# A change to a kernel

A Trainium2 kernel in raw Bass. Each change is traced through the code before it is run; then its result is given, and at the end why.

## The inputs

The reference program's inputs, by name, type and shape:

~~~text
x: float32 [8, 512, 256]
ctx_1024: float32 [8, 1601, 256]
L0_attn_Wq: float32 [256, 256]
L0_attn_bq: float32 [256]
L0_attn_Wk: float32 [256, 256]
L0_attn_bk: float32 [256]
L0_attn_Wv: float32 [256, 256]
L0_attn_bv: float32 [256]
L0_attn_Wo: float32 [256, 256]
L0_attn_bo: float32 [256]
L0_attn_rel_k: float32 [41, 16]
L0_attn_rel_v: float32 [41, 16]
L0_xattn_wq: float32 [256, 1024]
L0_xattn_wk: float32 [256, 1024]
L0_xattn_wv: float32 [256, 1024]
L0_xattn_wo: float32 [1024, 256]
L0_xattn_bo: float32 [256]
L0_xattn_w1: float32 [256, 1024]
L0_xattn_b1: float32 [1024]
L0_xattn_w2: float32 [1024, 256]
L0_xattn_b2: float32 [256]
L0_xattn_ln1_g: float32 [256]
L0_xattn_ln1_b: float32 [256]
L0_xattn_ln2_g: float32 [256]
L0_xattn_ln2_b: float32 [256]
L0_ffn_w_gate: float32 [704, 256]
L0_ffn_w_up: float32 [704, 256]
L0_ffn_w_down: float32 [256, 704]
~~~

## The kernel

This version passes the check below. Parts that the changes do not touch are left out, as marked.

~~~python
import numpy as np
NB, S, E, H, HD = 8, 512, 256, 16, 16
T = S // 128
MAX_REL = 20
VD = HD + 1
EV = H * VD
BAND = 2 * MAX_REL
NREL = BAND + 1
PAD = MAX_REL
ROW = PAD + S + PAD
WIN = 128 + BAND
FAR = 128 + MAX_REL
NFAR = S - FAR
WP = WIN + NFAR
# ... lines 15 to 24 left out
FF = 704
NFF = (FF + 127) // 128
FLAST = FF - (NFF - 1) * 128
QB = 16
EPS = 1e-5
HG = 4
NG = H // HG
GR = 88
NGR = FF // GR
BIG = 3.0e38
BINADE, TO_ROUND = 0x40800000, 0x0B400000
ROUND = 1.5 * 2.0 ** 22
UNDER = 2.0 ** -24 - 1.0
ARENA = 26976
HC = H // 2
TAB0 = HC * NREL + 5 * 4 * VD + EV + 2 * E
START_MEMSETS = 3
# ... lines 42 to 48 stand in the diff
MP = NM // PASSES
FIRST = -6
MBANKS = (2, 3, 4, 5)
LOADS = ((0, 1), (1, 4), (4, 8), (8, 12), (12, 13))
EQ = HG * 128
SLOTS_AT = {("band", 0): (-6, -5), ("band", 1): (-4,), ("band", 2): (-3,), ("band", 3): (-2,),
            ("wo", 0): (-1,), ("wo", 1): (0,), ("wo", 2): (1,), ("wo", 3): (2,), "ln": (3, 4, 5, 6),
            ("x", -1): (7, 8, 9), ("x", 0): (10, 11, 12), ("x", 1): (13, 14), ("x", 2): (15, 16), ("x", 3): (17, 18),
            "yn": (19, 20, 21), ("h", 1): (22,), ("h", 3): (23,), ("h", 5): (24,), ("h", 7): (25,)}
SLOTS_Q = (0, 0, 0, 1, 1, 1, 2, 2)
NORM_AT = 5
LOADS_K = ((0, 3), (3, 6), (6, 8))
OWN = {"dve_start": 60, "dve_prep": 8, "dve_norm": 2, "dve_scale": 1, "dve_attn": 8, "dve_tail": 63,
       "pool_tail": 4}
def build(nc, bass, mybir, d, out):
# ... lines 64 to 68 left out
    with ctx:
# ... lines 70 to 72 left out
        def sem(name, start=1):
            made = ctx.enter_context(nc.semaphore(name))
            starts.append((made, start))
            return made
# ... lines 77 to 90 left out
        wgT, wuT, wdT = sb("wgT", [128, 2, FF]), sb("wuT", [128, 2, FF]), sb("wdT", [128, NFF, E])
# ... lines 92 to 99 left out
        am, qsc, qrc = (sb(n, [128, 2, FF // QB]) for n in ("am", "qsc", "qrc"))
# ... lines 101 to 103 left out
        arena = sb("arena", [128, ARENA])
        used = [0]
        def carve(n, shape, at=None):
            lo = used[0] if at is None else at
            used[0] = lo + n
            assert used[0] <= ARENA, used[0]
            v = arena[:, lo:lo + n]
            if len(shape) == 2:
                return v.rearrange("p (a b) -> p a b", a=shape[0])
            if len(shape) == 3:
                return v.rearrange("p (a b c) -> p a b c", a=shape[0], b=shape[1])
            return v
# ... lines 116 to 118 left out
        vcur_at = used[0]
        Vcur = carve(T * EV, (T, H, VD))
        ot_at = used[0]
        OT = carve(T * 512, (T, 512))
        far_at = used[0]
        Kfar = carve(H * NFAR // 2, (H * NFAR // 2,)).bitcast(bf16).rearrange("p (h s) -> p h s", h=H)
        band_at = used[0]
        Pband = carve(T * H * BAND, (T, H, BAND))
        only_attn = band_at + T * H * NREL + T * H
        Wz = carve(NFAR + 2 * HG * WP, (NFAR + 2 * HG * WP,), only_attn)
        Wn = Wz[:, NFAR:].rearrange("p (j c) -> p j c", c=WP)
# ... lines 130 to 137 left out
        ctx_at = used[0]
# ... lines 139 to 143 left out
        qparts, kparts = (carve(PARTS * 512, (PARTS * 512,), PARTS * 512 * i).bitcast(bf16)
                          .rearrange("p (i c s) -> p i c s", i=PARTS, c=2) for i in range(2))
        xnT, xn = carve(1024, (2, 512)), carve(1024, (T, E))
        assert used[0] <= H * S // 2 + H * 64
        QT, KT = (carve(1024, (2, S), ot_at + 1024 * i) for i in range(2))
        assert used[0] <= far_at
# ... lines 150 to 157 left out
        hT = carve(4096, (NF, 512), far_at)
        yr = carve(1024, (T, E))
        assert used[0] <= only_attn
        zf = carve(1024, (T, E), vcur_at)
        xq = zf
        gs = carve(2 * FF, (2, FF), only_attn)
        xqT = carve(1024, (2, 512))
        qv, qe = (carve(2 * FF, (2, FF)) for _ in range(2))
# ... lines 166 to 179 stand in the diff
        qw = carve(2 * FF, (2, FF))
        rel0 = carve(TAB0, (TAB0,))
        PS = ctx.enter_context(nc.psum_tensor("PS", [128, 8 * 512], f32))
        def bank(i, lo=0, hi=512, parts=128):
            return PS[0:parts, i * 512 + lo:i * 512 + hi]
        bias_scr, prob_scr, q_scr, k_scr, far_scr = d["bias_scr"], d["prob_scr"], d["q_scr"], d["k_scr"], d["far_scr"]
        waits_alone = sem("waits_alone")
        consts_loaded = sem("consts_loaded")
# ... lines 188 to 191 left out
        setup_pool = sem("setup_pool")
# ... lines 193 to 220 left out
        vcur_ready = sem("vcur_ready")
# ... lines 222 to 225 left out
        eb_stored = [sem(f"eb_stored{g}") for g in range(NG)]
# ... lines 227 to 241 left out
        gt_act = sem("gt_act")
        gt_dve = sem("gt_dve")
        kvt_psum = sem("kvt_psum")
        kvt_ready = sem("kvt_ready")
        m_psum = sem("m_psum")
        m_act = sem("m_act")
        part0_ready = sem("part0_ready")
# ... lines 249 to 254 stand in the diff
        scores_ready = sem("scores_ready")
        scores_biased = sem("scores_biased")
        margins_zero = sem("margins_zero")
        far_ready = sem("far_ready")
        far_part = sem("far_part")
        win_loaded = [sem("win_loaded0"), sem("win_loaded1")]
        probs_ready = sem("probs_ready")
# ... lines 262 to 301 left out
        quant_v = sem("quant_v")
# ... lines 303 to 306 left out
        xqT_psum = sem("xqT_psum")
# ... lines 308 to 313 left out
        dn_psum = sem("dn_psum")
        out_ready = sem("out_ready")
        out_stored = sem("out_stored")
        class Steps:
# ... lines 318 to 324 left out
            def close(self):
                assert self.n == OWN[self.name], (self.name, self.n)
# ... lines 327 to 332 left out
        def norm_stats(eng, st, srcs, var, lo=0, have_stats=False):
            hi = lo + len(srcs)
            for i, x in zip(range(lo, hi), srcs):
# ... lines 336 to 339 left out
            for i in range(lo, hi):
                st(eng.bn_aggr(mv[:, i, :], bnst[:, i, :]))
            eng.wait_ge(st.sem, st.all())
            eng.tensor_scalar(rstd[:, lo:hi], mv[:, lo:hi, 1], EPS, None, ALU.add).then_inc(var, 1)
        def norm_apply(eng, srcs, outs, done, inv, turn, lo=0):
            eng.wait_ge(inv, turn + 1)
            for i, (x, y) in enumerate(zip(srcs, outs)):
                eng.tensor_scalar(y, x, mv[:, lo + i, 0:1], rstd[:, lo + i:lo + i + 1], ALU.subtract, ALU.mult).then_inc(done, 1)
# ... lines 348 to 364 left out
        def quant_divide(eng, X, p, parts, n):
            eng.tensor_tensor(qv[0:parts, p, 0:n].rearrange("p (b c) -> p b c", c=QB),
                              X.rearrange("p (b c) -> p b c", c=QB), bcast(qrc[0:parts, p, 0:n // QB], QB),
                              ALU.mult).then_inc(quant_v, 1)
        def quant_round(eng, st, p, parts, n, k):
            v, e, q = qv[0:parts, p, 0:n], qe[0:parts, p, 0:n], qc[0:parts, p, 0:n]
            eng.wait_ge(quant_v, k + 2)
            st(eng.tensor_scalar(e.bitcast(i32), v.bitcast(i32), BINADE, TO_ROUND, ALU.bitwise_and, ALU.bitwise_or))
            eng.wait_ge(st.sem, st.all())
            st(eng.scalar_tensor_tensor(v, e, ROUND, v, ALU.max, ALU.add))
# ... lines 375 to 381 left out
        wjobs = [("g", GR, 2 * E, i) for i in range(NGR // 2)] + [("u", GR, 2 * E, i) for i in range(NGR // 2)] \
            + [("d", 128, FF, i) for i in range(2)]
        NQ0 = len(wjobs)
        XQ = 2
        NXQ = T // XQ
        TROOTS = 3 + NXQ
        QPB = NXQ + T
# ... lines 389 to 403 left out
        def all_slots(slot, nb):
            for i in range(FIRST, CSTEPS):
                slot(nb, i)
# ... lines 407 to 413 left out
        def _(sp):
# ... lines 415 to 430 left out
            def load_ctx(nb):
                for k, (lo, hi) in enumerate(LOADS):
                    if hi < CT:
                        src = d["ctx"][ds(nb, 1), lo * 128:hi * 128, :].rearrange("o (k p) e -> p (o k) e", p=128)
                        sp.dma_start(cn[:, lo:hi, :], src).then_inc(ctx_loaded[k], 16)
                    else:
                        src = d["ctx"][ds(nb, 1), lo * 128:CTX, :].rearrange("o p e -> (o p) e")
                        sp.dma_start(cn[0:CLAST, lo, :], src).then_inc(ctx_loaded[k], 16)
# ... lines 439 to 442 left out
            def load_q(nb, t, g):
                sp.dma_start(Qp[:, g * HG:(g + 1) * HG, :],
                             q_scr[:, g * HG:(g + 1) * HG, t * 128:(t + 1) * 128]).then_inc(q_loaded[g], 16)
            def heads_out(dst, slot, c):
                return dst[slot * HD:(slot + 1) * HD, c * HC:(c + 1) * HC, :].rearrange("d h s -> h d s")
            def store_eb(nb, t, g):
                sp.wait_ge(eb_ready, NG * (T * nb + t) + g + 2)
                sp.sem_inc(waits_alone, 1)
                sp.dma_start(bias_scr[t, g * HG:(g + 1) * HG].rearrange("h (p r) -> p h r", r=SKEW)[:, :, BAND:BAND + 128],
                             Eb[:, eb_slot(t, g), :, :]).then_inc(eb_stored[g], 16)
            def load_window(nb, t, g):
                m = (nb * T + t) * NG + g
# ... lines 455 to 462 left out
            def first_window(nb, g, done):
                sp.wait_ge(bias_stored, 16 * T * (nb + 1) + 1)
                sp.sem_inc(waits_alone, 1)
                sp.wait_ge(done, NQ0 + nb * QPB + 1)
                sp.sem_inc(waits_alone, 1)
                load_window(nb, 0, g)
            def prepare(nb):
# ... lines 470 to 472 left out
                sp.sem_inc(waits_alone, 1)
                for i in range(PARTS):
                    for c in range(2):
                        sp.dma_start(heads_out(k_scr, i, c), kparts[:, i, c, :]).then_inc(parts_stored, 16)
                sp.wait_ge(far_ready, 3 * (nb + 1) + 1)
                sp.sem_inc(waits_alone, 1)
                sp.wait_ge(far_part, 2 * (nb + 1) + 1)
# ... lines 480 to 493 stand in the diff
                sp.sem_inc(waits_alone, 1)
                for lo, hi in LOADS_K:
# ... lines 496 to 511 stand in the diff
                    sp.sem_inc(waits_alone, 1)
                    sp.dma_start(prob_scr[t, g * HG:(g + 1) * HG, 0:128 * WIN].rearrange("h (p r) -> p h r", r=WIN),
                                 P[:, (g % 2) * HG:(g % 2 + 1) * HG, t * 128:t * 128 + WIN]).then_inc(p_stored[g % 2], 16)
                def load_band(t, g):
                    sp.wait_ge(p_stored[g % 2], 16 * ((b * T + t) * 2 + g // 2 + 1) + 1)
                    sp.sem_inc(waits_alone, 1)
                    sp.dma_start(Pband[:, t, g * HG:(g + 1) * HG, :],
                                 prob_scr[t, g * HG:(g + 1) * HG, :].rearrange("h (p r) -> p h r", r=SKEW)[:, :, 0:BAND]).then_inc(band_loaded[t], 16)
                def attn_tile(t, last):
                    for g in range(NG):
                        if g + 2 < NG:
                            load_window(b, t, g + 2)
                        elif not last:
                            load_window(b, t + 1, g + 2 - NG)
                        if not last:
# ... lines 527 to 529 left out
                            store_eb(b, t + 1, g)
# ... lines 531 to 533 left out
                    load_band(t, NG - 1)
                for t in range(T):
                    attn_tile(t, t == T - 1)
                sp.wait_ge(pv_done, T * NG * (b + 1) + 1)
                sp.sem_inc(waits_alone, 1)
                sp.wait_ge(mass_ready, T * NG * (b + 1) + 1)
# ... lines 540 to 544 left out
                prepare(b + 1)
                def store_out(t):
                    sp.wait_ge(out_ready, T * b + t + 2)
                    sp.sem_inc(waits_alone, 1)
                    sp.dma_start(out[ds(b, 1), t * 128:(t + 1) * 128, :].rearrange("o p e -> (o p) e"),
                                 yout[:, t, :]).then_inc(out_stored, 16)
                store_out(0)
                first_window(b + 1, 0, quant_v)
# ... lines 553 to 558 stand in the diff
            for k in range(2):
                sp.wait_ge(win_loaded[k], 16 * (T * 2 * NB + 1) + 1)
            for g in range(NG):
                sp.wait_ge(q_loaded[g], 16 * (T * NB + 1) + 1)
        @block.gpsimd
        def _(pool):
            pool.memset(mhalf[:], -0.5).then_inc(setup_pool, 1)
            pool.memset(zeros[:], 0.0).then_inc(setup_pool, 1)
            pool.memset(arena[:, 0:H * SKEW], 0.0).then_inc(setup_pool, 1)
            pool.wait_ge(consts_loaded, 16 * 11 + 1)
            for k, (kind, parts, n, i) in enumerate(wjobs):
# ... lines 570 to 574 left out
            def slot(nb, s):
# ... lines 576 to 582 left out
            def add_bo(nb):
                pool.wait_ge(xn_ready, T * (nb + 1) + 1)
                pool.sem_inc(waits_alone, 1)
                pool.tensor_tensor(xin[:], xin[:], rows[:, V_BO:V_BO + 1, :].broadcast_to([128, T, E]), ALU.add)\
                    .then_inc(xb_ready, 1)
            def far_edge(nb, t, g):
                if t == 0 and g == 0:
                    pool.wait_ge(r_act, 2 * T * (nb + 1) + 1)
                    pool.sem_inc(waits_alone, 1)
                if t:
                    pool.wait_ge(eb_stored[(g + 2) % NG], 16 * (T * nb + t + (1 if g >= 2 else 0)) + 1)
                    pool.sem_inc(waits_alone, 1)
                pool.tensor_tensor(Eb[:, eb_slot(t, g), :, :], tail_mask[:].unsqueeze(1).broadcast_to([128, HG, 128]),
                                   bcast(Rb[:, t, g * HG:(g + 1) * HG, BAND], 128), ALU.mult).then_inc(eb_ready, 1)
            def key_rest(nb):
                pool.wait_ge(far_ready, 3 * nb + 2)
                pool.sem_inc(waits_alone, 1)
                pool.wait_ge(part0_ready, 2 * nb + 2)
                pool.sem_inc(waits_alone, 1)
                pool.tensor_tensor(Krest[:], KT[:], kparts[:, 0], ALU.subtract).then_inc(rest_ready, 1)
            def far_rest(nb):
                pool.wait_ge(far_part, 2 * nb + 2)
                pool.sem_inc(waits_alone, 1)
                pool.tensor_tensor(KfarT, KfarT, farparts[0], ALU.subtract).then_inc(far_ready, 1)
            def query_rest(nb):
                pool.wait_ge(part0_ready, 2 * nb + 3)
                pool.sem_inc(waits_alone, 1)
                pool.tensor_tensor(Qrest, QT[:], qparts[:, 0], ALU.subtract).then_inc(rest_ready, 1)
            def last_part(nb, i):
                parts, rest = ((kparts, Krest), (qparts, Qrest))[i]
                pool.wait_ge(part1_ready, 2 * nb + i + 2)
                pool.sem_inc(waits_alone, 1)
                pool.tensor_tensor(parts[:, 2], rest, parts[:, 1], ALU.subtract).then_inc(part2_ready, 1)
            def last_far(nb):
                pool.wait_ge(far_part, 2 * nb + 3)
                pool.sem_inc(waits_alone, 1)
                pool.wait_ge(m2_psum, T * nb + 1)
                pool.sem_inc(waits_alone, 1)
                pool.tensor_tensor(farparts[2], KfarT, farparts[1], ALU.subtract).then_inc(far_ready, 1)
            def margins(g):
                if g == 0:
                    pool.memset(Wz[:, 0:NFAR], 0.0).then_inc(margins_zero, 1)
                pool.memset(Wn[:, g * HG:(g + 1) * HG, WIN:WP], 0.0).then_inc(margins_zero, 1)
            def pads():
                pool.memset(P[:, :, 0:PAD], 0.0).then_inc(setup_pool, 1)
                pool.memset(P[:, :, PAD + S:ROW], 0.0).then_inc(setup_pool, 1)
            def values(nb):
                pool.wait_ge(v_ready, 2 * (nb + 1) + 1)
                pool.sem_inc(waits_alone, 1)
                pool.memset(Vcur[:, :, :, HD:VD].rearrange("p t h o -> p (t h) o"), 1.0).then_inc(vcur_ready, 1)
                pool.tensor_copy(Vcur[:, 0, :, 0:HD], V[:, 0, :].rearrange("p (h d) -> p h d", d=HD)).then_inc(vcur_ready, 1)
                for t in range(1, T):
                    pool.tensor_tensor(Vcur[:, t, :, 0:HD], V[:, t, :].rearrange("p (h d) -> p h d", d=HD),
                                       rows[:, V_EDGE, :].rearrange("p (h d) -> p h d", d=HD), ALU.add).then_inc(vcur_ready, 1)
            all_slots(slot, 0)
            root(pool, rstd[:, 0:T], x_var, x_rstd, 1)
            add_bo(0)
            key_rest(0)
            far_rest(0)
            last_part(0, 0)
            last_far(0)
            query_rest(0)
            last_part(0, 1)
            for g in range(NG):
                far_edge(0, 0, g)
            values(0)
            margins(0)
            margins(1)
            pads()
            with pool.Fori(0, NB) as b:
# ... lines 653 to 662 stand in the diff
                    pool.sem_inc(waits_alone, 1)
                    pool.tensor_tensor(prod[:], P[:, (g % 2) * HG:(g % 2 + 1) * HG, t * 128 + BAND:t * 128 + BAND + 128],
                                       mass_mask[:].unsqueeze(1).broadcast_to([128, HG, 128]), ALU.mult).then_inc(mass_mul, 1)
                for t in range(T):
                    for g in range(NG):
                        if t + 1 < T:
                            far_edge(b, t + 1, g)
                        edge_mass(t, g)
# ... lines 671 to 680 left out
                for t in range(T):
                    pool.wait_ge(qx_ready, T * b + t + 2)
                    pool.sem_inc(waits_alone, 1)
                    pool.tensor_tensor(yr[:, t, :], Qx[:, t, :], rows[:, V_XBO, :], ALU.add).then_inc(y_res, 1)
# ... lines 685 to 689 left out
                for t in range(T):
                    pool.wait_ge(y_ready, T * b + t + 2)
                    pool.sem_inc(waits_alone, 1)
                    st(pool.tensor_tensor(yr[:, t, :], y[:, t, :], rows[:, V_XB2, :], ALU.add))
                    pool.wait_ge(st.sem, st.all())
                    pool.sem_inc(waits_alone, 1)
                    pool.tensor_tensor(yr[:, t, :], yr[:, t, :], xin[:, t, :], ALU.add).then_inc(y2_res, 1)
# ... lines 697 to 701 left out
                def finish_xq(i):
                    quant_finish(pool, xq[:, XQ * i:XQ * (i + 1), :].rearrange("p a b -> p (a b)"), i % 2, 128, XQ * E,
                                 NQ0 + b * QPB + i)
                def divide(t):
                    pool.wait_ge(quant_s, T * b + t + 2)
                    pool.sem_inc(waits_alone, 1)
                    quant_divide(pool, gs[:, t % 2, :], t % 2, 128, FF)
                def finish(t):
                    quant_finish(pool, qc[:, t % 2, :], t % 2, 128, FF, NQ0 + b * QPB + NXQ + t)
# ... lines 711 to 720 left out
                divide(0)
                last_part(b + 1, 1)
                finish_xq(1)
                divide(1)
                finish(0)
                divide(2)
                far_edge(b + 1, 0, 0)
# ... lines 728 to 747 stand in the diff
            def evac_g(nb, p):
                act.wait_ge(cg_done, cstep(nb, (p + 1) * CT - 1))
                act.activation(Gs[:, p * MP:p * MP + 2, :].rearrange("p a b -> p (a b)"), bank(4), ACT.Copy).then_inc(g_act, 1)
            def slot(nb, s):
                j = s + 3
                if 0 <= j < CSTEPS:
                    n = crows(j % CT)
# ... lines 755 to 787 left out
            def key_part0(nb):
                act.wait_ge(kT_ready, 2 * (nb + 1) + 1)
                act.activation(kparts[:, 0], KT[:], ACT.Copy).then_inc(part0_ready, 1)
            def far_part0(nb):
                act.wait_ge(far_ready, 3 * nb + 2)
                act.activation(farparts[0], KfarT, ACT.Copy).then_inc(far_part, 1)
# ... lines 794 to 796 left out
            def far_part1(nb):
                act.wait_ge(far_ready, 3 * nb + 3)
                act.activation(farparts[1], KfarT, ACT.Copy).then_inc(far_part, 1)
# ... lines 800 to 803 left out
            def query_part0(nb):
                act.wait_ge(qT_ready, 2 * (nb + 1) + 1)
                act.activation(qparts[:, 0], QT[:], ACT.Copy).then_inc(part0_ready, 1)
            def query_part1(nb):
                act.wait_ge(rest_ready, 2 * nb + 3)
                act.activation(qparts[:, 1], Qrest, ACT.Copy).then_inc(part1_ready, 1)
# ... lines 810 to 819 left out
            def store_band(nb, t):
                act.wait_ge(r_act, 2 * (T * nb + t + 1) + 1)
                act.dma_start(bias_scr[t].rearrange("h (p r) -> p h r", r=SKEW)[:, :, 0:BAND],
                              Rb[:, t, :, 0:BAND]).then_inc(bias_stored, 16)
            all_slots(slot, 0)
# ... lines 825 to 836 left out
            query_part1(0)
            for t in range(T):
                copy_r(0, t)
            for t in range(T):
                store_band(0, t)
            with act.Fori(0, NB) as b:
                def slots(at):
                    for s in SLOTS_AT[at]:
                        slot(b + 1, s)
                def exps(t, h):
                    g, j = divmod(h, HG)
                    tile = b * T + t
                    u, m = tile * H + h, tile * NG + g
# ... lines 850 to 858 left out
                def evac(t, h):
                    m, j = (b * T + t) * NG + h // HG, h % HG
# ... lines 861 to 863 left out
                def attn_act(t, last):
                    for h in range(H):
# ... lines 866 to 869 left out
                        if t == 0 and h == HG - 1:
                            act.wait_ge(out_stored, 16 * T * b + 1)
                        if h % HG != DVE_EVAC:
                            evac(t, h)
                    act.wait_ge(pv_done, (b * T + t + 1) * NG + 1)
                    if t >= 2:
                        act.wait_ge(eb_stored[t], 16 * T * (b + 1) + 1)
                    if not last:
                        act.activation(Vcur[:, t + 1, :, 0:HD], V[:, t + 1, :].rearrange("p (h d) -> p h d", d=HD), ACT.Copy)\
# ... lines 879 to 920 left out
                    act.activation(hT[:, f, :], bank(f % 4), ACT.Gelu, bias=cols[:, 4 + f:5 + f]).then_inc(h_ready, 1)
                    if f % 2:
                        slots(("h", f))
                evac_g(b + 1, 1)
                def copy_xq(i):
                    act.wait_ge(xqT_psum, NXQ * b + i + 2)
                    act.activation(xqT[:, :, XQ * i * 128:XQ * (i + 1) * 128],
                                   bank(3 * (i + 1)).rearrange("p (c t) -> p c t", c=2), ACT.Copy).then_inc(xqT_ready, 1)
                def silu(t):
                    act.wait_ge(gu_psum, T * b + t + 2)
                    g0 = (t % 2) * 3 * 512
# ... lines 932 to 939 stand in the diff
                    act.activation(hqT[:, t % 2, 4, :], bank(7, 0, 128), ACT.Copy).then_inc(ht_ready, 1)
                    act.activation(hqT[0:FLAST, t % 2, 5, :], bank(7, 128, 256, FLAST), ACT.Copy).then_inc(ht_ready, 1)
                copy_xn(b + 1)
                copy_key(b + 1)
                copy_gt(b + 1)
                key_part0(b + 1)
                far_part0(b + 1)
                key_part1(b + 1)
                far_part1(b + 1)
                copy_m(b + 1)
                copy_query(b + 1)
# ... lines 951 to 971 stand in the diff
        @block.vector
        def _(dve):
            st = Steps(dve_start, "dve_start")
            dve.wait_ge(consts_loaded, 16 * 11 + 1)
            dve.sem_inc(waits_alone, 1)
            dve.tensor_tensor(cols[:, C_FAR:C_FAR + 1], cols[:, C_FAR:C_FAR + 1], cols[:, C_FAR + 1:C_FAR + 2], ALU.subtract)\
                .then_inc(tables_ready, 1)
# ... lines 979 to 986 left out
            dve.tensor_tensor(rows[:, V_BV, :], rows[:, V_BV, :], rel0[:, o + EV:o + EV + E], ALU.add).then_inc(tables_ready, 1)
# ... lines 988 to 1000 left out
            for k, (kind, parts, n, i) in enumerate(wjobs):
# ... lines 1002 to 1024 left out
            def slot(nb, s):
                i = s - FIRST
                if i < CT:
                    n, p = crows(i), i % 2
                    st = Steps(dve_norm, "dve_norm", nb * CT + i)
                    k = [k for k, (lo, hi) in enumerate(LOADS) if lo <= i < hi][0]
# ... lines 1031 to 1036 left out
                    dve.tensor_scalar(crs[0:n, p:p + 1], cmv[0:n, p, 1:2], EPS, None, ALU.add).then_inc(c_var, 1)
                    st.close()
                j = s + 2
                if 0 <= j < CSTEPS:
# ... lines 1041 to 1043 left out
                    st(dve.tensor_reduce(css[0:n, j % 2, :], csq[0:n, j % 2, :].rearrange("p (h c) -> p h c", c=XD), AX.X, ALU.add))
# ... lines 1045 to 1048 left out
                if 0 <= i < CT:
# ... lines 1050 to 1057 left out
                    dve.scalar_tensor_tensor(x, x, crs[0:n, p:p + 1], rows[0:n, V_B1, :], ALU.mult, ALU.add)\
# ... lines 1059 to 1074 left out
                    dve.tensor_tensor(KVT[:, 4 * j:4 * j + 4, :], bank(4 + j).rearrange("p (a b) -> p a b", a=4),
                                      pair_mask[:].unsqueeze(1).broadcast_to([128, 4, 128]), ALU.mult).then_inc(kvt_ready, 1)
            def far_keys(nb):
                dve.wait_ge(kT_ready, 2 * (nb + 1) + 1)
                dve.tensor_scalar(KfarT, KT[:, :, FAR:S], cols[:, C_FAR:C_FAR + 1], None, ALU.add).then_inc(far_ready, 1)
            all_slots(slot, 0)
            evac_g(0, 1)
            norm_x(0)
# ... lines 1083 to 1089 stand in the diff
                def bias(t, h):
                    g, j = divmod(h, HG)
                    tile = b * T + t
                    u = tile * H + h
                    at = NFAR + ((g % 2) * HG + j) * WP + PAD - t * 128
                    if j == 0:
                        dve.wait_ge(win_loaded[g % 2], 16 * (tile * 2 + g // 2 + 1) + 1)
                    dve.wait_ge(scores_ready, u + 2)
                    dve.sem_inc(waits_alone, 1)
                    dve.tensor_tensor_reduce(out=bank(j), in0=bank(j), in1=Wz[:, at:at + S], scale=-0.25, scalar=BIG,
                                             op0=ALU.add, op1=ALU.min, accum_out=nmax[:, j:j + 1]).then_inc(scores_biased, 1)
                def evac(t, h):
                    m, j = (b * T + t) * NG + h // HG, h % HG
# ... lines 1103 to 1105 left out
                def edge_sum(t, g):
                    m = (b * T + t) * NG + g
                    dve.wait_ge(mass_mul, m + 2)
                    dve.tensor_reduce(mass[:, t, g * HG:(g + 1) * HG], prod, AX.X, ALU.add).then_inc(mass_ready, 1)
# ... lines 1110 to 1132 left out
                def combine(t):
                    dve.wait_ge(f_psum, T * b + t + 2)
                    summed = bank(2 + t % 2, 0, EV).rearrange("p (h c) -> p h c", c=VD)
                    st(dve.reciprocal(rl[:, t, :], summed[:, :, HD]))
                    dve.wait_ge(st.sem, st.all())
                    st(dve.tensor_tensor(Oraw[:, t, :].rearrange("p (h c) -> p h c", c=HD), summed[:, :, 0:HD], bcast(rl[:, t, :], HD),
                                         ALU.mult))
                    dve.wait_ge(st.sem, st.all())
                    dve.tensor_tensor(Oraw[:, t, :], Oraw[:, t, :], rows[:, V_BV, :], ALU.add).then_inc(attn_ready, 1)
# ... lines 1142 to 1148 left out
                for t in range(T):
                    dve.wait_ge(wo_psum, T * b + t + 2)
                    dve.wait_ge(xb_ready, b + 2)
                    dve.tensor_tensor(xin[:, t, :], xin[:, t, :], bank(2 + t % 2, 0, E), ALU.add).then_inc(x1_ready, 1)
# ... lines 1153 to 1163 left out
                dve.tensor_scalar(rstd[:, 0:T], mv[:, 0:T, 1], EPS, None, ALU.add).then_inc(t_var, 1)
# ... lines 1165 to 1168 left out
                dve.tensor_scalar(rstd2[:], mv[:, 0:T, 1], EPS, None, ALU.add).then_inc(t_var, 1)
# ... lines 1170 to 1180 left out
                dve.tensor_scalar(QnT[:, 1, :], bank(1), cols[:, C_G1 + 1:C_G1 + 2], cols[:, C_B1 + 1:C_B1 + 2], ALU.mult, ALU.add).then_inc(qnT_ready, 1)
                def sum_q(t):
                    p = t % 2
                    dve.wait_ge(sq_ready, T * b + t + 2)
                    st(dve.tensor_reduce(ss[:, p, :], sq.rearrange("p (h c) -> p h c", c=XD), AX.X, ALU.add))
# ... lines 1186 to 1198 left out
                for t in range(T):
# ... lines 1200 to 1210 left out
                    dve.tensor_tensor(y[:, t, :], yr[:, t, :], bank(7, 256, 512), ALU.add).then_inc(y_ready, 1)
# ... lines 1212 to 1218 left out
                dve.tensor_scalar(rstd[:, 0:T], mv[:, 0:T, 1], EPS, None, ALU.add).then_inc(t_var, 1)
# ... lines 1220 to 1225 left out
                dve.tensor_scalar(ynT[:, 1, :], bank(3), cols[:, C_G2 + 1:C_G2 + 2], cols[:, C_B2 + 1:C_B2 + 2], ALU.mult, ALU.add).then_inc(ynT_ready, 1)
# ... lines 1227 to 1230 left out
                def add_x2(t):
                    dve.wait_ge(m2_psum, T * b + t + 2)
                    dve.wait_ge(y2_res, T * b + t + 2)
                    dve.tensor_tensor(x2[:, t, :], yr[:, t, :], bank(t % 2, 0, E), ALU.add).then_inc(x2_ready, 1)
                def stats_x2(i):
                    dve.wait_ge(x2_ready, T * b + XQ * (i + 1) + 1)
                    norm_stats(dve, st, [x2[:, t, :] for t in range(XQ * i, XQ * (i + 1))], t_var, XQ * i)
                def scale_xq(i):
                    some = range(XQ * i, XQ * (i + 1))
                    norm_apply(dve, [x2[:, t, :] for t in some], [zf[:, t, :] for t in some], zf_ready, t_rstd,
                               TROOTS * b + 4 + i, XQ * i)
                    dve.wait_ge(zf_ready, T * b + XQ * (i + 1) + 1)
                    quant_scale(dve, st, zf[:, XQ * i:XQ * (i + 1), :].rearrange("p a b -> p (a b)"), i % 2, 128, XQ * E,
                                NQ0 + b * QPB + i)
                def count_xq(i):
                    quant_round(dve, st, i, 128, XQ * E, NQ0 + b * QPB + i)
                def gate_h(t):
                    g0 = (t % 2) * 3 * 512
                    dve.wait_ge(silu_ready, T * b + t + 2)
                    dve.tensor_tensor(gs[:, t % 2, :], gs[:, t % 2, :], PS[:, g0 + FF:g0 + 2 * FF], ALU.mult).then_inc(hh_ready, 1)
                    dve.wait_ge(hh_ready, T * b + t + 2)
                    quant_scale(dve, st, gs[:, t % 2, :], t % 2, 128, FF, NQ0 + b * QPB + NXQ + t, divide=False)
                def count_h(t):
# ... lines 1254 to 1262 stand in the diff
                stats_x2(0)
                copy_gt(b + 1)
                far_keys(b + 1)
                scale_xq(0)
                add_x2(2)
                mask_kv(b + 1)
                count_xq(0)
                add_x2(3)
                stats_x2(1)
                scale_xq(1)
                gate_h(0)
                count_xq(1)
                gate_h(1)
                count_h(0)
                gate_h(2)
# ... lines 1278 to 1289 stand in the diff
                return pe.matmul(o, l, r, start=start, stop=stop, **kw)
            def tr(o, i):
                return pe.transpose(o, i, ident[0:i.shape[0], 0:i.shape[0]])
            pe.wait_ge(consts_loaded, 16 * 11 + 1)
            pe.sem_inc(waits_alone, 1)
            for k, (kind, parts, n, i) in enumerate(wjobs):
                pe.wait_ge(quant_out, 2 + k + 2)
                if k:
                    pe.wait_ge(qwT_ready, 2 * k + 1)
                if kind == "d":
                    for c in range(NFF):
                        w = min(128, FF - c * 128)
# ... lines 1302 to 1307 left out
            pe.wait_ge(qwT_ready, 2 * NQ0 + 1)
# ... lines 1309 to 1313 left out
            def slot(nb, s):
# ... lines 1315 to 1401 left out
            all_slots(slot, 0)
# ... lines 1403 to 1408 left out
            project_v(0)
            for t in range(T):
                relative(0, t)
            with pe.Fori(0, NB) as b:
                def slots(at):
                    for s in SLOTS_AT[at]:
                        slot(b + 1, s)
# ... lines 1416 to 1423 stand in the diff
                    u = (b * T + t) * H + h
                    near = min(t * 128 + FAR, S)
                    if j == 0:
                        pe.wait_ge(q_loaded[g], 16 * (b * T + t + 1) + 1)
                    if t or g:
                        pe.wait_ge(probs_ready, u - HG + 2)
                    i = mm(bank(j, 0, near), Qp[:, h, :], Kp[:, h, 0:near], True, True)
                    if near < S:
                        i = mm(bank(j, near, S), Qp[:, h, :], Kfar[:, h, near - FAR:NFAR], True, True)
                    i.then_inc(scores_ready, 1)
                def transpose_probs(t, h):
                    tile = b * T + t
                    g, j = divmod(h, HG)
                    m = tile * NG + g
# ... lines 1438 to 1440 left out
                    else:
                        pe.wait_ge(pt_copied[0], 3 * m + (0, 2, 1)[j] - 2 + 3)
                    for k in range(T):
                        i = tr(bank(TBANKS[j], k * 128, (k + 1) * 128),
                               P[:, g % 2 * HG + j, PAD + k * 128:PAD + (k + 1) * 128])
                    i.then_inc(transposed, 1)
                def weigh(t, g):
# ... lines 1448 to 1453 stand in the diff
                    for k in range(T):
                        for j in range(HG):
                            h = g * HG + j
                            i = mm(PS[32 * j:32 * j + VD, 6 * 512 + g * 128:6 * 512 + (g + 1) * 128],
                                   Vcur[:, k, h, :], PTs[:, j, k * 128:(k + 1) * 128],
                                   g == 0 and k == 0, True, skip_group_check=True)
                    i.then_inc(pv_done, 1)
                def attn_pe(t, last):
                    for g in range(NG):
# ... lines 1463 to 1471 left out
                    weigh(t, NG - 1)
# ... lines 1473 to 1478 left out
                def transpose_band(t):
                    pe.wait_ge(fa_act, T * b + t + 1)
                    pe.wait_ge(fa_dve, 2 * (T * b + t) + 1)
                    pe.wait_ge(band_loaded[t], 16 * NG * (b + 1) + 1)
                    pe.wait_ge(mass_ready, (T * b + t + 1) * NG + 1)
# ... lines 1484 to 1489 left out
                def weigh_band(t):
# ... lines 1491 to 1496 left out
                    for g in range(NG):
# ... lines 1498 to 1584 left out
                def transpose_xq(i):
                    pe.wait_ge(quant_out, 2 + NQ0 + b * QPB + i + 2)
# ... lines 1587 to 1593 left out
                    ins.then_inc(xqT_psum, 1)
                def gate_up(t):
                    if t == 0:
                        pe.wait_ge(x2_ready, T * (b + 1) + 1)
                    if t == 1:
                        pe.wait_ge(v_ready, 2 * (b + 2) + 1)
                    if t >= 2:
                        pe.wait_ge(hh_ready, T * b + t)
                    pe.wait_ge(xqT_ready, NXQ * b + t // XQ + 2)
                    g0 = (t % 2) * 3 * 512
                    for w, o, lo, hi in ((wgT, 0, 0, 512), (wgT, 0, 512, FF), (wuT, FF, 0, 1024 - FF), (wuT, FF, 1024 - FF, FF)):
                        for c in range(2):
                            i = mm(PS[:, g0 + o + lo:g0 + o + hi], xqT[:, c, t * 128:(t + 1) * 128], w[:, c, lo:hi], c == 0, c == 1)
                    i.then_inc(gu_psum, 1)
                def down(t):
                    pe.wait_ge(quant_out, 2 + NQ0 + b * QPB + NXQ + t + 2)
                    if t == 0:
                        pe.wait_ge(r_act, 2 * T * (b + 2) + 1)
                    for c in range(NFF):
                        w = min(128, FF - c * 128)
                        i = tr(bank(6 + c // 4, (c % 4) * 128, (c % 4 + 1) * 128, w), qc[:, t % 2, c * 128:c * 128 + w])
                    i.then_inc(ht_psum, 1)
                    pe.wait_ge(ht_ready, 3 * (T * b + t + 1) + 1)
                    if t == 0:
                        pe.wait_ge(hh_ready, T * b + 4)
                    if t >= 2:
                        pe.wait_ge(out_ready, T * b + t)
                    for c in range(NFF):
                        w = min(128, FF - c * 128)
                        i = mm(bank(t % 2, 0, E), hqT[0:w, t % 2, c, :], wdT[0:w, c, :], c == 0, c == NFF - 1)
                    i.then_inc(dn_psum, 1)
# ... lines 1625 to 1632 left out
                context_out(b + 1)
                project_query(b + 1)
                transpose_xq(0)
                gate_up(0)
                project_v(b + 1)
                relative(b + 1, 0)
                gate_up(1)
                relative(b + 1, 1)
# ... lines 1641 to 1650 stand in the diff
    f = np.float32
    def halves(w):
        return np.ascontiguousarray(w.reshape(-1, 128, w.shape[1]).transpose(1, 0, 2))
    d = {"x": np.concatenate([a["x"], np.zeros((1, S, E), f)]), "ctx": np.concatenate([a["ctx_1024"], np.zeros((1, CTX, E), f)])}
    d["wq"], d["wk"] = halves(a["L0_attn_Wq"].T), halves(a["L0_attn_Wk"].T)
    d["wv"], d["wo"] = halves(a["L0_attn_Wv"].T), halves(a["L0_attn_Wo"].T)
    d["cwq"], d["cwk"], d["cwv"] = (halves(a["L0_xattn_" + n]) for n in ("wq", "wk", "wv"))
    d["cwo"], d["w1"], d["w2"] = (halves(a["L0_xattn_" + n]) for n in ("wo", "w1", "w2"))
# ... lines 1659 to 1665 left out
    d["cols"] = np.concatenate([a["L0_attn_bq"].reshape(2, 128).T, a["L0_attn_bk"].reshape(2, 128).T,
                                a["L0_xattn_b1"].reshape(8, 128).T]
                               + [a["L0_xattn_" + n].reshape(2, 128).T for n in ("ln1_g", "ln1_b", "ln2_g", "ln2_b")]
                               + [np.tile(rk[r], 128 // HD)[:, None] for r in (BAND, 0)], axis=1)
    def tables(kt, vt):
        bk = np.zeros((128, HC, NREL), f)
        for j in range(HC):
            bk[j * HD:(j + 1) * HD, j, :] = kt.T
        bv = np.zeros((H, BAND, H, VD), f)
        br = np.zeros((H, H, VD), f)
        for h in range(H):
            bv[h, :, h, 0:HD] = vt[0:BAND]
            br[h, h, 0:HD] = vt[BAND]
# ... lines 1679 to 1700 left out
def kernel(**inputs):
# ... lines 1702 to 1710 left out
    d["q_scr"] = nc.dram_tensor("q_scr", [len(SLOTS_Q) * HD, H, S], mybir.dt.bfloat16, kind="Internal").ap()
    d["k_scr"] = nc.dram_tensor("k_scr", [PARTS * HD, H, S], mybir.dt.bfloat16, kind="Internal").ap()
    d["far_scr"] = nc.dram_tensor("far_scr", [PARTS * HD, H, NFAR], mybir.dt.bfloat16, kind="Internal").ap()
    out = nc.dram_tensor("out", [NB, S, E], mybir.dt.float32, kind="ExternalOutput").ap()
# ... lines 1715 to 1717 left out
~~~

## The check

Each version is built for the chip and then run in the instruction-level simulator with its race detector on. The run must end, and the outputs must be finite and agree with the reference within bounds. A version can fail by a data race, a semaphore race, a deadlock, NaN or inf, wrong values, a read of memory that it has not written, or a refusal by the build. The simulator fills memory that was never written with NaN and refuses most reads of bytes that still belong to an earlier tile.

## Change 1, to the kernel above

~~~diff
--- before.py
+++ after.py
@@ -42,7 +42,7 @@
 PARTS = 3
 TBANKS = (4, 5, 7, 5)
 DVE_EVAC = 1
-STORES = 4 * PARTS + 16
+STORES = 2 * PARTS + 16
 PASSES = 2
 CSTEPS = PASSES * CT
 HALF = INNER // PASSES
@@ -166,14 +166,14 @@
         gt_at = used[0]
         used[0] += 2 * 2 * FF
         qc = carve(2 * FF, (2, FF))
-        hq_at = used[0]
         hqT = carve(2 * NFF * 128, (2, NFF, 128))
         x2 = carve(1024, (T, E))
         yout = x2
         GT = [carve(1024, (NM, 128), gt_at), xn.rearrange("p t e -> p (t e)").rearrange("p (m c) -> p m c", c=128)]
-        KfarT = carve(2 * NFAR, (2, NFAR), hq_at)
+        KfarT = carve(2 * NFAR, (2, NFAR), gt_at + 1024)
         farparts = [carve(NFAR, (NFAR,), at).bitcast(bf16).rearrange("p (c s) -> p c s", c=2)
                     for at in (used[0], used[0] + NFAR, far_at)]
+        assert 1024 + 4 * NFAR <= 4 * FF
         raw_wg = carve(NGR * E, (NGR, E), H * SKEW)
         raw_wu = carve(NGR * E, (NGR, E))
         raw_wd = carve(2 * FF, (2, FF))
@@ -249,6 +249,7 @@
         rest_ready = sem("rest_ready")
         part1_ready = sem("part1_ready")
         part2_ready = sem("part2_ready")
+        far_stored = sem("far_stored")
         parts_stored = sem("parts_stored")
         k_loaded = sem("k_loaded")
         q_loaded = [sem(f"q_loaded{g}") for g in range(NG)]
@@ -480,14 +481,25 @@
                 sp.sem_inc(waits_alone, 1)
                 for i in range(PARTS):
                     for c in range(2):
-                        sp.dma_start(heads_out(far_scr, i, c), farparts[i][:, c, :]).then_inc(parts_stored, 16)
+                        sp.dma_start(heads_out(far_scr, i, c), farparts[i][:, c, :]).then_inc(far_stored, 16)
+                def store_q(part):
+                    for slot in range(len(SLOTS_Q)):
+                        if SLOTS_Q[slot] == part:
+                            for c in range(2):
+                                sp.dma_start(heads_out(q_scr, slot, c), qparts[:, part, c, :]).then_inc(parts_stored, 16)
+                sp.wait_ge(part0_ready, 2 * (nb + 1) + 1)
+                sp.sem_inc(waits_alone, 1)
+                store_q(0)
+                sp.wait_ge(far_stored, 16 * 2 * PARTS * (nb + 1) + 1)
+                sp.sem_inc(waits_alone, 1)
+                for lo, hi in LOADS_K:
+                    sp.dma_start(Kfar[lo * HD:hi * HD, :, :], far_scr[0:(hi - lo) * HD]).then_inc(k_loaded, 16)
                 sp.wait_ge(part1_ready, 2 * (nb + 1) + 1)
                 sp.sem_inc(waits_alone, 1)
+                store_q(1)
                 sp.wait_ge(part2_ready, 2 * (nb + 1) + 1)
                 sp.sem_inc(waits_alone, 1)
-                for slot, part in enumerate(SLOTS_Q):
-                    for c in range(2):
-                        sp.dma_start(heads_out(q_scr, slot, c), qparts[:, part, c, :]).then_inc(parts_stored, 16)
+                store_q(2)
                 sp.wait_ge(parts_stored, 16 * STORES * (nb + 1) + 1)
                 sp.sem_inc(waits_alone, 1)
                 sp.wait_ge(v_psum, 2 * (nb + 1) + 1)
@@ -496,16 +508,16 @@
                     sp.dma_start(Kp[lo * HD:hi * HD, :, :], k_scr[0:(hi - lo) * HD]).then_inc(k_loaded, 16)
                 for g in range(NG):
                     load_q(nb, 0, g)
-                for lo, hi in LOADS_K:
-                    sp.dma_start(Kfar[lo * HD:hi * HD, :, :], far_scr[0:(hi - lo) * HD]).then_inc(k_loaded, 16)
-                for g in range(NG):
-                    store_eb(nb, 0, g)
+                store_eb(nb, 0, 0)
+                store_eb(nb, 0, 1)
             sp.wait_ge(qwT_ready, 2 * NQ0 + 1)
             sp.dma_start(xin[:], d["x"][0].rearrange("(t p) e -> p t e", p=128)).then_inc(x_loaded, 16)
             load_ctx(0)
             prepare(0)
             first_window(0, 0, quant_v)
             first_window(0, 1, quant_c)
+            store_eb(0, 0, 2)
+            store_eb(0, 0, 3)
             with sp.Fori(0, NB) as b:
                 def store_probs(t, g):
                     sp.wait_ge(probs_ready, (b * T + t) * H + (g + 1) * HG + 1)
@@ -553,6 +565,8 @@
                 store_out(1)
                 store_out(2)
                 first_window(b + 1, 1, quant_c)
+                store_eb(b + 1, 0, 2)
+                store_eb(b + 1, 0, 3)
                 store_out(3)
             sp.wait_ge(out_stored, 16 * T * NB + 1)
             sp.wait_ge(k_loaded, 16 * 2 * len(LOADS_K) * (NB + 1) + 1)
@@ -653,10 +667,11 @@
                 def slots(at):
                     for s in SLOTS_AT[at]:
                         slot(b + 1, s)
-                pool.wait_ge(out_stored, 16 * T * b + 1)
-                pool.sem_inc(waits_alone, 1)
                 def edge_mass(t, g):
                     m = (b * T + t) * NG + g
+                    if t == 0 and g == 0:
+                        pool.wait_ge(out_stored, 16 * T * b + 1)
+                        pool.sem_inc(waits_alone, 1)
                     pool.wait_ge(probs_ready, (m + 1) * HG + 1)
                     pool.sem_inc(waits_alone, 1)
                     pool.wait_ge(mass_ready, m + 1)
@@ -728,20 +743,22 @@
                 far_edge(b + 1, 0, 1)
                 finish(1)
                 divide(3)
-                far_edge(b + 1, 0, 2)
-                far_edge(b + 1, 0, 3)
-                pool.wait_ge(xqT_psum, NXQ * (b + 1) + 1)
-                pool.sem_inc(waits_alone, 1)
-                values(b + 1)
                 finish(2)
                 pool.wait_ge(quant_v, NQ0 + (b + 1) * QPB + 1)
                 pool.sem_inc(waits_alone, 1)
                 margins(0)
                 finish(3)
                 margins(1)
+                far_edge(b + 1, 0, 2)
+                far_edge(b + 1, 0, 3)
                 pool.wait_ge(ht_psum, T * (b + 1) + 1)
                 pool.sem_inc(waits_alone, 1)
+                pool.wait_ge(far_stored, 16 * 2 * PARTS * (b + 2) + 1)
+                pool.sem_inc(waits_alone, 1)
                 pads()
+                pool.wait_ge(xqT_psum, NXQ * (b + 1) + 1)
+                pool.sem_inc(waits_alone, 1)
+                values(b + 1)
                 st.close()
         @block.scalar
         def _(act):
@@ -932,8 +949,6 @@
                     act.activation(gs[:, t % 2, :], PS[:, g0:g0 + FF], ACT.Silu).then_inc(silu_ready, 1)
                 def copy_hq(t):
                     act.wait_ge(ht_psum, T * b + t + 2)
-                    if t == 0:
-                        act.wait_ge(parts_stored, 16 * STORES * (b + 2) + 1)
                     if t >= 2:
                         act.wait_ge(dn_psum, T * b + t - 1 + 1)
                     act.activation(hqT[:, t % 2, 0:4, :].rearrange("p a b -> p (a b)"), bank(6), ACT.Copy).then_inc(ht_ready, 1)
@@ -951,21 +966,21 @@
                 copy_xq(0)
                 query_part0(b + 1)
                 silu(0)
+                query_part1(b + 1)
                 copy_v(b + 1)
                 copy_r(b + 1, 0)
-                query_part1(b + 1)
+                silu(1)
                 store_band(b + 1, 0)
-                silu(1)
                 copy_r(b + 1, 1)
                 copy_xq(1)
+                silu(2)
                 store_band(b + 1, 1)
-                silu(2)
                 copy_r(b + 1, 2)
+                silu(3)
+                store_band(b + 1, 2)
                 copy_r(b + 1, 3)
-                store_band(b + 1, 2)
+                copy_hq(0)
                 store_band(b + 1, 3)
-                copy_hq(0)
-                silu(3)
                 copy_hq(1)
                 copy_hq(2)
                 copy_hq(3)
@@ -1083,7 +1098,10 @@
             copy_gt(0)
             far_keys(0)
             mask_kv(0)
-            with dve.Fori(0, NB) as b:
+            def add_out(b, t):
+                dve.wait_ge(dn_psum, T * b + t + 2)
+                dve.tensor_tensor(yout[:, t, :], x2[:, t, :], bank(t % 2, 0, E), ALU.add).then_inc(out_ready, 1)
+            def batch(b):
                 def slots(at):
                     for s in SLOTS_AT[at]:
                         slot(b + 1, s)
@@ -1254,9 +1272,6 @@
                     if t >= 2:
                         dve.wait_ge(ht_psum, T * b + t)
                     quant_round(dve, st, t % 2, 128, FF, NQ0 + b * QPB + NXQ + t)
-                def add_out(t):
-                    dve.wait_ge(dn_psum, T * b + t + 2)
-                    dve.tensor_tensor(yout[:, t, :], x2[:, t, :], bank(t % 2, 0, E), ALU.add).then_inc(out_ready, 1)
                 evac_g(b + 1, 1)
                 add_x2(0)
                 add_x2(1)
@@ -1278,12 +1293,17 @@
                 count_h(1)
                 gate_h(3)
                 count_h(2)
-                add_out(0)
                 count_h(3)
-                add_out(1)
-                add_out(2)
-                add_out(3)
+                add_out(b, 0)
+                add_out(b, 1)
                 st.close()
+            batch(0)
+            with dve.Fori(0, NB - 1) as b:
+                add_out(b, 2)
+                add_out(b, 3)
+                batch(b + 1)
+            add_out(NB - 1, 2)
+            add_out(NB - 1, 3)
         @block.tensor
         def _(pe):
             def mm(o, l, r, start, stop, **kw):
@@ -1416,8 +1436,6 @@
                 pe.wait_ge(out_ready, T * b + 1)
                 pe.sem_inc(waits_alone, 1)
                 pe.wait_ge(r_act, 2 * T * (b + 1) + 1)
-                pe.wait_ge(vcur_ready, (T + 1) * (b + 1) + 1)
-                pe.sem_inc(waits_alone, 1)
                 pe.wait_ge(k_loaded, 16 * 2 * len(LOADS_K) * (b + 1) + 1)
                 def scores(t, h):
                     g, j = divmod(h, HG)
@@ -1448,6 +1466,9 @@
                     tile = b * T + t
                     pe.wait_ge(pt_copied[0], 3 * (tile * NG + g + 1) + 3)
                     pe.wait_ge(pt_copied[1], tile * NG + g + 2)
+                    if t == 0 and g == 0:
+                        pe.wait_ge(vcur_ready, (T + 1) * (b + 1) + 1)
+                        pe.sem_inc(waits_alone, 1)
                     if g == 0:
                         pe.wait_ge(o_evac, tile + 1)
                         pe.wait_ge(vcur_moved, b * (T - 1) + t + 1)
@@ -1641,10 +1662,9 @@
                 transpose_xq(1)
                 gate_up(2)
                 relative(b + 1, 2)
+                gate_up(3)
                 relative(b + 1, 3)
-                down(0)
-                gate_up(3)
-                for t in range(1, T):
+                for t in range(T):
                     down(t)
 def _arrange(inputs):
     a = {k: np.asarray(v) for k, v in inputs.items()}
~~~

### Trace

1. Hunks in order.
- STORES: 28 to 22.
- Arena: KfarT moves from hq_at to gt_at+1024. farparts[0] and farparts[1] follow it, with a new assert.
- New semaphore far_stored.
- SP prepare: far stores count on far_stored; q stores are split by part; the Kfar load moves up; store_eb of groups 2 and 3 moves behind first_window(…,1).
- Pool: the out_stored wait moves into edge_mass; far_edge(b+1,0,2/3) and values move late; the loop's pads() gets a far_stored wait.
- Act: copy_hq loses its parts_stored wait; silu, copy_r, store_band and query_part1 are reordered.
- DVE: batch 0 is peeled; add_out 2 and 3 move behind the loop edge.
- PE: the vcur_ready wait moves into weigh; gate_up(3) and relative(3) come before down(0).

2. Counts. k stores are 3·2=6 and q stores 8·2=16, so 22 = 2·3+16. far_stored gets 6 DMAs per batch, waited on at 16·6·(nb+1)+1. Batch 0 gives 97, and the pool's loop wait 16·6·(b+2)+1 at b=0 is 193, which is batch 1. k_loaded still gets 3+3 per batch. Every wait is on a full total, as the Trainium skill's DMA page requires (only the complete increment means that all data landed). These counts hold.

3. Arena arithmetic. NFAR=364, WP=168+364=532, so Wz takes 364+8·532=4620 from only_attn. gs 1408, xqT 1024, qv 1408 and qe 1408 put gt_at at only_attn+5248. `carve` with `at` resets used[0], so KfarT is 6272..7000, farparts[0] 7000..7364 and farparts[1] 7364..7728. qc is 8064..9472 and hqT 9472..11008. The assert reads 1024+1456=2480 <= 2816. The later carve of raw_wg has an explicit address, so qw and rel0 do not move.

4. copy_hq without parts_stored. Previously KfarT and farparts[0..1] filled hq_at..hq_at+1456, inside hqT's 1536. They have left it, so nothing printed still needs that wait on hqT.

5. Early Kfar load. Kfar starts at far_at, over farparts[2] and hT. farparts[2] is protected by `sp.wait_ge(far_stored, …)` right before the load. hT is protected because last_far waits `m2_psum, T*nb + 1`, and the far stores wait far_ready from it. Where Qrest lies is left out; no claim rests on it.

6. DVE peel. batch(0), then Fori 0..6 runs add_out(b,2), add_out(b,3), batch(b+1), then add_out(7,2) and add_out(7,3): every tile once and in order. down(2) needs out_ready T·b+2 and down(3) needs T·b+3; add_out(b,0) and add_out(b,1) inside batch supply them. count_h(3) now precedes add_out(b,0), but needs only ht_psum T·b+3, which is down(1)'s transpose, and down(1) needs no out_ready. No cycle here.

7. Act, PE and Pool order. far_edge(b+1,0,0) waits r_act for copy_r(3), now behind silu(3). silu(3) needs gate_up(3), which needs hh_ready T·b+3, so gate_h(1). On the pool, divide(1) and divide(2) stand before far_edge, and gate_h(2) needs silu(2), which Act issues earlier. down(0) waits r_act and finish(0); finish(0) precedes far_edge. first_window(b+1,0) waits on store_band(3), behind copy_hq(0), behind down(0); none of these needs SP. It progresses.

8. SP eb stores. load_window for groups 0 and 1 has its stores in prepare; groups 2 and 3 are stored before the loop, where attn_tile(0) loads them. SP waits for far_edge(b+1,0,2), which follows margins(1) and finish(3); the latter needs count_h(3). At loop start, far_edge(b,1,0) waits eb_stored[2], issued by then.

9. vcur_ready. values gives T+1=5 increments; weigh(0,0) waits 5(b+1)+1 before the first matmul that reads Vcur. Act's Vcur copies follow pv_done. That is ordered.

10. P against the new farparts place. P's carve is left out. Its rows are ROW=552 wide, 8 of them, 4416 words. The loop's pads() waits ht_psum, the last read of qc (8064..9472), and the change adds `pool.wait_ge(far_stored, 16 * 2 * PARTS * (b + 2) + 1)` in front of the same pads(). Both indicate that P covers this part of the arena. Placed directly after Wz, P runs 4620..9036. A row border at 4620+5·552=7380 makes pads write 7360..7400, inside farparts[0] and farparts[1]. Even elsewhere, 728 consecutive words inside P must contain a pad, since borders are 552 apart.

11. exps writes P's interior in the loop. Does that meet the far stores? exps waits for scores, PE waits k_loaded, and the Kfar load was issued after SP's far_stored wait. This closes it for every batch, and for batches 1 onward the explicit pool wait closes pads as well.

12. And batch 0's pads? The preamble is `values(0)`, `margins(0)`, `margins(1)`, `pads()`, and pads() itself is only two memsets with no wait. The far stores of batch 0 are issued by SP's prepare(0) after far_ready ≥ 4 and far_part ≥ 3, and read farparts[0] and farparts[1]. The pool's waits between last_far(0) and pads() are part0_ready, part1_ready, r_act and v_ready: signals from Act, not store completions. Within printed code only SP waits on batch 0's far_stored (97); the pool's first far_stored wait is 193, after this memset. k_loaded, which would imply it, is waited on by PE in the loop, later than r_act(0).

13. Does anything else order the memset behind those DMA reads? The old copy_hq wait was also in the loop. The DMA's read and the pool's write belong to different agents, and issue order carries nothing; the skill's DMA page makes the completion semaphore the only ordering. Some preamble lines of Act and PE are left out, but no printed line there consumes a store completion. Before the change these bytes lay in hqT, above P in this layout, so the preamble needed no wait.

14. Weighing. No count error or cycle shows. The one fault is the unguarded first pads(): Pool writes P's margins while batch 0's far_scr stores may still read farparts[0] and farparts[1]. It appears on the first pass and depends on no later schedule, because an order-based detector finds no edge. The remaining doubt is P's hidden carve. Forecast: a data race.

Verdict before the run: it fails with a data race (chance of passing: 14 in 100).

### Result

The version failed with a data race.

~~~text
RaceCondition: Single-core race (core 0)
WRITE(arena) without proper synchronization with prior op READ(arena) that updates far_stored to 49, but this WRITE only waited on far_stored >= 0. The prior op is SDMA packets on HWDGE queue of SP (qSPDynamicHW) engines 0,1,2,3,4,5,6,7 (#42 on engine 0).
Prior Instruction I-268 :  SP DMACopy out=[dt.bfloat16@far_scr_set+93184:[[364, 8], [5824, 16], [1, 364]]] in=[dt.bfloat16@arena_set+44488:[[53952, 128], [1, 1], [1, 364]]] queue=qSPDynamicHW mode=Copy oob_is_err=True cce_op=AluOpType.bypass single_packet=False ant_dge_precooked=False  update:S[far_stored]+=16
Current Instruction I-1233 :  PL Memset out=[dt.float32@arena_set+19500:[[26976, 128], [552, 8], [1, 20]]] mode=Const constant=0  update:S[setup_pool]++1
~~~

## Trying a fix

Step 12 found it: I-1233 is the preamble's `pads()`, and I-268 is batch 0's third far store, part 1, taking far_stored to 49. The memset waited only for 0. The preamble needs the loop's guard at batch 0's full total, 97.

~~~diff
--- before.py
+++ after.py
@@ -663,4 +663,6 @@
             margins(0)
             margins(1)
+            pool.wait_ge(far_stored, 16 * 2 * PARTS + 1)
+            pool.sem_inc(waits_alone, 1)
             pads()
             with pool.Fori(0, NB) as b:
~~~

Six stores raise far_stored from 1 to 97, so both memsets follow every batch 0 read. The stores need only far signals that Pool gives before `pads()`, so no cycle appears. Batch 1's increments follow SP's own wait for 97, so the count cannot race. The loop already waits for 193 and onward. The remaining risk is a second fault in the reordered loop, which the first run may not have reached; most printed orderings there hold. Chance of passing: 82 in 100.

The patched version failed with a data race.

~~~text
RaceCondition: Single-core race (core 0)
WRITE(arena) without proper synchronization with prior op READ(arena) which is Pool instruction #179, but this WRITE is only synchronized with Pool instructions through #178.
Prior Instruction I-1845 :  PL TensorTensor out=[dt.float32@arena_set+18016:[[26976, 128], [1, 704]]] in=[dt.float32@arena_set+15584:[[26976, 128], [1, 704]], dt.float32@qrc_set+44:[[88, 128], [1, 44], [0, 16]]] op=AluOpType.mult  update:S[quant_v]++1
Current Instruction I-3403 : ACT Activation wait:S[gu_psum]>=R[Activation_tmp_3014] out=[dt.float32@arena_set+15584:[[26976, 128], [1, 704]]] in=[dt.float32@PS_set+1536:[[4096, 128], [1, 704]], 0, 1, 0] func=ActivationFunctionType.Silu  update:S[silu_ready]++1
~~~

### A second try, on top of the first

The first fault is gone; another that it hid now shows. I-1845 is Pool's `divide(1)`, reading `gs[:, 1, :]` at 15584 into `qv`; I-3403 is `silu(3)`, writing those 704 words. Before, `silu(3)` stood behind `copy_hq(0)`, whose `ht_psum` wait led through `down(0)` and `finish(0)` to `divide(1)`. The change puts it earlier. `gate_up(3)` waits only for `hh_ready` of `gate_h(1)` and the second `xqT_ready`, likely reaching Pool no further than `finish_xq(1)`, just before `divide(1)`. `silu(2)` remains covered, since `divide(0)` precedes `finish_xq(1)`. A repair must make `silu(3)` wait for tile 1's divide. Job NQ0 + b * QPB + NXQ + 1 brings `quant_v` to that number plus 2. A wait in `silu` keeps the new order.

~~~diff
--- before.py
+++ after.py
@@ -947,4 +947,6 @@
                                    bank(3 * (i + 1)).rearrange("p (c t) -> p c t", c=2), ACT.Copy).then_inc(xqT_ready, 1)
                 def silu(t):
+                    if t == 3:
+                        act.wait_ge(quant_v, NQ0 + b * QPB + NXQ + t)
                     act.wait_ge(gu_psum, T * b + t + 2)
                     g0 = (t % 2) * 3 * 512
~~~

`count_h(1)` already waits for this same count, and later divides follow in Pool's order, so the number is sound. `divide(1)` also follows the scale's reads of `gs`. Before it Pool needs only `silu(0)`, `silu(1)`, `query_part1` and quantizer steps, all earlier on Act or independent of `silu(3)`, so no cycle forms. A third fault may still lie in the late `values`, the early `Kfar` load or the moved `add_out`, parts of which rest on unprinted lines. Chance of passing: 75 in 100.

The patched version passed the check.

The pass confirms both waits together: Pool's for 97 and Act's on `quant_v` clear the two reported races. They cure rather than quiet them, and give up the overlap of `pads()` with the far stores and of `silu(3)` with `divide(1)`; what stands behind each wait on its engine is held as well. The patched version was not run on a chip. "The stores need only far signals that Pool gives" is false: SP also waits for Act's `far_part`. "Pool needs only" guessed at left-out lines.

## Why change 1 failed

Two rules decide. An engine's write is ordered after a DMA's read by a wait, direct or through other signals, on the DMA's full completion count, and not by issue order; the Trainium skill's DMA page says that only the full count means completion. Before the change `farparts[0]` and `farparts[1]` lay in hqT, above P, where `copy_hq(0)` waited for `parts_stored`; the preamble's memset therefore needed no wait. The change put them under P, and the preamble's `pads()` got no wait.

The second rule is that an engine may rewrite bytes only after a wait, or a chain of waits, that reaches their earlier readers on other engines. For gs[1] a chain through `copy_hq(0)` supplied that, and no wait in `silu` named it.

A chip could store zeros as far-key parts; how often was not measured.

The trace in hindsight. Steps 10, 12 and 13 decided the first race. The message settles step 10's guess about P's left-out carve: 19500 is 4620 past `only_attn`, which is 14880 (44488 / 2 less the 7364 of step 3).

Step 14, "The one fault is the unguarded first pads()", is false: once that race was cured, the next run showed a second one, between `silu(3)` and `divide(1)` on gs[1]. Step 7 tested the new order of Act and PE only for progress. The patched version passed with a wait for each.

Step 6's "needs only ht_psum" is also too narrow: `quant_round` waits `quant_v, k + 2` as well, so `count_h(3)` needs divide(3) on Pool. No printed wait on that path leads back to `add_out(b, 0)`, so its finding of no cycle stands.

To carry over. When a buffer read by DMA moves under another tile, check every write to that tile, the preamble's included, for an ordering, direct or through other waits, behind the DMA's full completion count. When an engine's calls are reordered, list which buffer reuse the old order protected, besides testing for deadlock.
